# A change to a kernel

A Trainium2 kernel in raw Bass. Each change is traced through the code before it is run; then its result is given, and at the end why.

## The inputs

From the reference program:

~~~python
kernel_name = 'mk_xattn_ffn_d1_seqx_r2_27e98e'
~~~

The reference program's inputs, by name, type and shape:

~~~text
x: float32 [1, 4096, 512]
ctx_1024: float32 [1, 3202, 512]
L0_xattn_Wq: float32 [512, 512]
L0_xattn_bq: float32 [512]
L0_xattn_Wk: float32 [512, 512]
L0_xattn_bk: float32 [512]
L0_xattn_Wv: float32 [512, 512]
L0_xattn_bv: float32 [512]
L0_xattn_Wo: float32 [512, 512]
L0_xattn_bo: float32 [512]
L0_ffn_W_experts: float32 [8, 512, 512]
L0_ffn_b_experts: float32 [8, 512]
L0_ffn_W_router: float32 [8, 512]
L0_ffn_b_router: float32 [8]
~~~

## The kernel

This version passes the check below. Parts that the changes do not touch are left out, as marked.

~~~python
from contextlib import ExitStack
import concourse.bass as bass
from concourse import mybir
F32 = mybir.dt.float32
F32R = mybir.dt.float32r
U32 = mybir.dt.uint32
ROW = 516
RSTD_AT, SHIFT_AT, MIX_AT = 512, 513, 514
I32 = mybir.dt.int32
ALU = mybir.AluOpType
ACT = mybir.ActivationFunctionType
AX = mybir.AxisListType
ds = bass.ds
P = 128
CH = 512
EPS = 1e-5
HEADS, DH = 16, 32
HG = P // DH
WIDEST = 30.0
# ... lines 20 to 31 stand in the diff
AHEAD_TILES = 2
SHIFT_PART = 2
TERMS = ((0, 0), (0, 1), (1, 0))
PIECE_ENDS = (1, 4, 7, 10, 13, 16, 19, 22)
def build_program(nc, x, ctxT, Wq, bq, Wk, bk, Wv, bv, Wo, bo, WeT, be, WrT, br, out):
    L, D = x.shape
    S = ctxT.shape[1]
    KT = D // P
    NG = HEADS // HG
    NC = L // CH
    NSC = -(-S // CH)
    NT = -(-S // P)
    SP_ = NT * P
    LAST = S - (NT - 1) * P
    NE = br.shape[0]
    SCALE = float(DH) ** -0.5
    TPC = CH // P
    def dram(name, shape, dt):
        return nc.dram_tensor(name, shape, dt, kind="Internal").ap()
    kh_d = dram("kh_scratch", [P, NG, SP_], F32)
    kl_d = dram("kl_scratch", [P, NG, SP_], F32)
    v_d = dram("v_scratch", [P, NT, D], F32)
    qh_d = dram("qh_scratch", [P, NG, L], F32)
    ql_d = dram("ql_scratch", [P, NG, L], F32)
    shift_d = dram("shift_scratch", [HG, NG, L], F32)
    o_d = dram("o_scratch", [HEADS, P, KT, 2 * P], F32)
    table = dram("token_rows", [L, 2 * ROW], F32)
    ctx = ExitStack()
    with ctx:
        def sb(name, shape, dt, where=None):
            return (where or ctx).enter_context(nc.sbuf_tensor(name, shape, dt))
        def sem(name):
            return ctx.enter_context(nc.semaphore(name))
        psum = ctx.enter_context(nc.psum_tensor("psum", [P, 8, CH], F32))
# ... lines 66 to 81 left out
        wo_lo_ready = sem("wo_lo_ready")
# ... lines 83 to 85 left out
        last = last_results(sb, sem, dram, shared_rows, o_d, o_stored)
# ... lines 87 to 94 left out
def projections(nc, mem, sb0, sem, psum, ident, ident_ready, unbounded, g):
    L, D, S, KT, NG, NC, NSC, NT, LAST, TPC = (g[n] for n in "L D S KT NG NC NSC NT LAST TPC".split())
    x, ctxT, kh_d, kl_d, v_d, qh_d, ql_d, SCALE = (g[n] for n in "x ctxT kh_d kl_d v_d qh_d ql_d SCALE".split())
    last_w = S - (NSC - 1) * CH
    with mem:
        def sb(name, shape, dt):
            return sb0(name, shape, dt, mem)
# ... lines 102 to 188 left out
        with nc.Block() as block:
            @block.sync
            def _(sp):
# ... lines 192 to 208 left out
                def store_kv(c, b, w):
# ... lines 210 to 216 left out
                    else:
# ... lines 218 to 220 left out
                        sp.dma_start(v_d[0:LAST, ds(c * TPC + full, 1), :], v_sb[b][0:LAST, full:full + 1, :]).then_inc(v_stored[b], 16)
# ... lines 222 to 258 left out
            def _(pool):
# ... lines 260 to 273 left out
                pool.tensor_tensor(w_lo[2][:], w_raw[2][:], w_hi[2][:].bitcast(F32), ALU.subtract).then_inc(wq_lo_ready, 1)
# ... lines 275 to 285 left out
            def _(act):
                for k in range(KT):
                    last = k == KT - 1
                    act.wait_ge(first_in[k], 32)
                    act.activation(w_hi[0][:, k, :], w_raw[0][:, k, :], ACT.Copy).then_inc(w_hi_ready if last else first_hi, 1)
                    act.activation(a_hi[0][:, k, :], raw[0][:, k, :], ACT.Copy).then_inc(c_hi if last else first_hi, 1)
                def ctx_chunk(c, b, i, w):
                    act.wait_ge(c_in[b], 16 * (i + b))
                    act.wait_ge(v_mm, (c - 1) * TPC)
                    act.activation(a_hi[b][:, :, 0:w], raw[b][:, :, 0:w], ACT.Copy).then_inc(c_hi, 1)
# ... lines 296 to 302 left out
                act.activation(w_hi[1][:], w_raw[1][:], ACT.Copy).then_inc(w_hi_ready, 1)
                act.wait_ge(w_in[2], 16)
                act.activation(w_hi[2][:], w_raw[2][:], ACT.Copy).then_inc(w_hi_ready, 1)
# ... lines 306 to 319 left out
                def x_split(c, b):
                    for k in range(KT):
                        act.wait_ge(x_turned, c * KT + (k + 1))
                        act.activation(a_hi[b][:, k, :], psum[:, k, :], ACT.Copy).then_inc(x_hi, 1)
# ... lines 324 to 345 left out
            def _(dve):
                def w_low(n):
                    dve.wait_ge(w_hi_ready, n + 1)
                    dve.tensor_tensor(w_lo[n][:], w_raw[n][:], w_hi[n][:].bitcast(F32), ALU.subtract).then_inc(w_lo_ready, 1)
                def ctx_low(c, b, w):
                    dve.wait_ge(c_hi, c + 1)
                    dve.tensor_tensor(a_lo[b][:, :, 0:w], raw[b][:, :, 0:w], a_hi[b][:, :, 0:w].bitcast(F32),
                                      ALU.subtract).then_inc(c_lo, 1)
                def k_low(c, b, w):
                    for j in range(NG):
                        dve.wait_ge(k_hi, c * NG + (j + 1))
                        dve.scalar_tensor_tensor(out=o_lo[b][:, j, 0:w], in0=psum[:, j, 0:w], scalar=bk_col[:, j:j + 1],
                                                 in1=o_hi[b][:, j, 0:w].bitcast(F32), op0=ALU.add, op1=ALU.subtract).then_inc(k_lo, 1)
                def v_chunk(c, b, i, w):
                    dve.wait_ge(v_stored[b], i * 16)
                    for t in range(-(-w // P)):
                        n = min(P, w - t * P)
                        dve.wait_ge(v_mm, c * TPC + (t + 1))
                        dve.tensor_tensor(v_sb[b][0:n, t, :], psum[0:n, 4 + t, :], bv_all[0:n, :], ALU.add).then_inc(v_out, 1)
                        if t == min(1, w // P - 1):
                            search(k_norms, c, K_SUM_BANK, w, k_summed, k_searched)
                def search(norms_of, c, bank, w, summed, searched):
                    dve.wait_ge(summed, c + 1)
                    dve.tensor_reduce(norms_of[:, ds(c, 1)], psum[:, bank, 0:w], AX.X, ALU.max).then_inc(searched, 1)
                for k in range(KT):
                    last = k == KT - 1
                    for wanted, now, ready in ((2 * k + 1, w_hi_ready, w_lo_ready), (2 * k + 2, c_hi, c_lo)):
                        dve.wait_ge(now if last else first_hi, 1 if last else wanted)
                        raw_k, hi_k, lo_k = (w_raw[0], w_hi[0], w_lo[0]) if ready is w_lo_ready else (raw[0], a_hi[0], a_lo[0])
                        dve.tensor_tensor(lo_k[:, k, :], raw_k[:, k, :], hi_k[:, k, :].bitcast(F32), ALU.subtract).then_inc(ready if last else first_lo, 1)
# ... lines 376 to 392 left out
                def ln(c, b, i):
# ... lines 394 to 408 left out
                    dve.tensor_scalar(var[:], mv[:, :, 1], EPS, None, ALU.add).then_inc(var_ready, 1)
# ... lines 410 to 420 left out
                def x_low(c, b):
                    for k in range(KT):
                        dve.wait_ge(x_hi, c * KT + (k + 1))
                        dve.tensor_tensor(a_lo[b][:, k, :], psum[:, k, :], a_hi[b][:, k, :].bitcast(F32),
                                          ALU.subtract).then_inc(x_lo, 1)
                def q_low(c, b, js):
                    for j in js:
                        dve.wait_ge(q_hi, c * NG + (j + 1))
                        dve.scalar_tensor_tensor(out=o_lo[b][:, j, :], in0=psum[:, 4 + j, :], scalar=bq_col[:, j:j + 1],
                                                 in1=o_hi[b][:, j, :].bitcast(F32), op0=ALU.add, op1=ALU.subtract).then_inc(q_lo, 1)
# ... lines 431 to 450 left out
                dve.tensor_reduce(k_norm[:], k_norms[:], AX.X, ALU.max).then_inc(fold, 1)
                dve.tensor_reduce(q_norm[:], q_norms[:], AX.X, ALU.max).then_inc(fold, 1)
# ... lines 453 to 455 left out
                dve.tensor_reduce(widest[:], psum[0:1, K_SUM_BANK, 0:P], AX.X, ALU.max).then_inc(fold, 1)
# ... lines 457 to 459 left out
                dve.tensor_scalar(too_wide[:], too_wide[:], -1.0, 1.0, ALU.mult, ALU.add).then_inc(fold, 1)
# ... lines 461 to 464 left out
            def _(pe):
                def products(bank, m, n, lhs, rhs):
                    terms = [(k, a, b) for k in range(KT) for a, b in ((0, 0), (0, 1), (1, 0))]
                    for q, (k, a, b) in enumerate(terms):
                        mm = pe.matmul(psum[0:m, bank, 0:n], lhs[a](k), rhs[b](k), start=q == 0, stop=q == len(terms) - 1)
                    return mm
                def sum_squares(c, bank, w, squared, summed):
                    pe.wait_ge(squared, (c + 1) * NG)
                    for j in range(NG):
                        mm = pe.matmul(psum[:, bank, 0:w], of_head[:, j, :], squares[:, j, 0:w], start=j == 0, stop=j == NG - 1)
# ... lines 475 to 491 left out
                for k in range(KT):
                    last = k == KT - 1
                    if not last:
# ... lines 495 to 499 left out
                    for j in range(NG):
                        terms = ((w_hi, a_hi), (w_hi, a_lo), (w_lo, a_hi))
                        for n, (W, A) in enumerate(terms):
                            mm = pe.matmul(psum[:, j, :], W[0][:, k, j * P:(j + 1) * P], A[0][:, k, :],
                                           start=k == 0 and n == 0, stop=last and n == len(terms) - 1)
                        if last:
# ... lines 506 to 547 left out
                        turn(c + 1, 1 - b)
                    q_products(c, b, range(half, NG))
                q_chunks(pe, q_chunk)
                pe.wait_ge(q_searched, NC - 1)
                sum_squares(NC - 1, Q_SUM_BANK, CH, q_squared, q_summed)
                pe.wait_ge(fold, 3)
# ... lines 554 to 565 stand in the diff
    o_left = sem("o_left")
    o_final = sem("o_final")
    return locals()
def load_queries(sp, g, b, it, count):
    for part, src in enumerate((g["qh_d"], g["ql_d"])):
        sp.dma_start(g["q_st"][b][:, part, :].bitcast(F32), src.rearrange("p j l -> p (j l)")[:, ds(it * CH, CH)]).then_inc(count, 16)
# ... lines 572 to 581 left out
def split_attended_high(act, g, i):
# ... lines 583 to 585 left out
    act.activation(attended_parts(g["q_st"], i)[0], attended(g["q_st"], i // 2)[:, :, i % 2, :].bitcast(F32), ACT.Copy).then_inc(g["attended_high"], 1)
def split_attended_low(dve, g, i):
    hi, lo = attended_parts(g["q_st"], i)
    dve.wait_ge(g["attended_high"], i + 1)
    dve.tensor_tensor(lo, attended(g["q_st"], i // 2)[:, :, i % 2, :].bitcast(F32), hi.bitcast(F32), ALU.subtract).then_inc(g["attended_low"], 1)
def project_rows(pe, psum, g, i, bank):
# ... lines 592 to 596 left out
    pe.matmul(psum[:, bank, :], picks, bo, start=True, stop=False)
    for t, (j, A, W) in enumerate(terms):
        mm = pe.matmul(psum[:, bank, :], A[:, j, :], W[:, j, :], start=False, stop=t == len(terms) - 1)
    mm.then_inc(g["wo_mm"], 1)
def store_result(eng, a, j, c):
    place = a["o_d"].rearrange("n (a d) k r -> n d a k r", d=DH)
    b, k = c % 2, c // 2
# ... lines 604 to 623 stand in the diff
    o = a["o_sb"][it % 2]
    dve.tensor_tensor(o, o, a["recip"], ALU.mult).then_inc(a["o_final"], 1)
def attention(nc, mem, sb0, sem, psum, unbounded, g):
    S, SP_, NG, NC, NT, LAST, SCALE, D, L = (g[n] for n in "S SP_ NG NC NT LAST SCALE D L".split())
    kh_d, kl_d, v_d, qh_d, ql_d, shift_d = (g[n] for n in "kh_d kl_d v_d qh_d ql_d shift_d".split())
    NIT = NG * NC
    NT = NT - 1
    REST = HG * LAST
    REST_ROWS = 2 * DH + REST
    STEPS = NT + 1
# ... lines 634 to 645 stand in the diff
        v_st = sb("v_st", [P, NT, P], F32)
        ones = sb("ones", [P, DH], F32)
        bo_raw = sb("bo_raw", [P, D], F32)
        rest_k_raw = sb("rest_k_raw", [P, NG, 2, LAST], F32)
        rest_k = sb("rest_k", [P, NG, 2, 3 * DH], F32R)
# ... lines 651 to 653 left out
        rest_ones = sb("rest_ones", [REST_ROWS, P], F32R)
        rest_mask = sb("rest_mask", [REST_ROWS, P], F32)
        rest_probs = sb("rest_probs", [REST_ROWS, CH], F32)
        rest_split = sb("rest_split", [REST_ROWS, CH], F32R)
        probs = sb("probs", [P, P_RING, HG, CH], F32)
        even_sums = [sb(f"even_sums{b}", [P, HG, CH], F32) for b in range(2)]
        odd_sums = sb("odd_sums", [P, HG, CH], F32)
        pile = sb("pile", [P, HG, CH], F32)
        wo_raw = even_sums[1]
        recip, o_sb = (results[n] for n in "recip o_sb".split())
# ... lines 664 to 666 left out
        cuts = [0, *PIECE_ENDS, NT]
        pieces = [(a, b - a) for a, b in zip(cuts, cuts[1:])]
        K_PIECES = len(pieces)
        piece_of = {a: n for n, (a, _) in enumerate(pieces)}
        filled = sem("filled")
        picks_filled = sem("picks_filled")
# ... lines 673 to 679 stand in the diff
        ma_q_in = sem("ma_q_in")
        ma_mm = sem("ma_mm")
        ma_max = sem("ma_max")
        ma_neg = sem("ma_neg")
        ma_fold = sem("ma_fold")
# ... lines 685 to 688 left out
        first_k_in = sem("first_k_in")
        first_v_in = sem("first_v_in")
        s_ready = sem("s_ready")
        first_done = sem("first_done")
        piled = sem("piled")
# ... lines 694 to 700 stand in the diff
        bo_high_ready, rest_in = g["bo_high_ready"], g["rest_in"]
# ... lines 702 to 714 stand in the diff
        def p_slot(it, t):
            return (it * NT + t) % P_RING
        def add_of(t):
            i = summed.index(t)
            return max(i - 2, i % 2)
# ... lines 720 to 726 left out
        with nc.Block() as block:
            @block.gpsimd
            def _(pool):
# ... lines 730 to 734 left out
                def pile_up(it, i):
                    t = PILED[i]
                    pool.wait_ge(exp_done, it * STEPS + place(t) + 1)
                    if i == 0:
                        if it > 0:
                            pool.wait_ge(added, it * adds)
                        pool.dma_start(out=pile[:], in_=probs[:, p_slot(it, t)]).then_inc(piled, 16)
# ... lines 742 to 760 stand in the diff
                    load_queries(sp, g, b, it, q_in[b])
                    if shifted:
                        load_shift(sp, g, b, it, q_in[b])
                def keys(j, before, n):
                    a, m = pieces[n]
                    if before is not None:
                        sp.wait_ge(s_ready, before * STEPS + place(a + m - 1) + 1)
                    sp.wait_ge(k_in[n % 2], 32 * (arrivals(j, n) - 1))
                    load_k(sp, j, a * P, piece_end(n) - a * P, k_in[n % 2])
                def values(j, before, n):
                    a, m = pieces[n]
                    if before is not None:
                        sp.wait_ge(pv_done, before * NT + (a + m))
                    sp.wait_ge(v_in[n % 2], 16 * (arrivals(j, n) - 1))
                    sp.dma_start(v_st[:, a:a + m, :], v_d[:, a:a + m, ds(j * P, P)]).then_inc(v_in[n % 2], 16)
                def result(it):
                    j, c = divmod(it, NC)
                    sp.wait_ge(o_final, it + 1)
                    store_result(sp, results, j, c)
                def fill_table(i):
                    rows = slice(i * L // FILL_ITS, (i + 1) * L // FILL_ITS)
                    sp.dma_start(g["table"][rows, ROW:ROW + D], g["x"][rows, :]).then_inc(g["table_filled"], 16)
                    sp.dma_start(g["table"][rows, ROW + D:2 * ROW], g["x"][rows, 0:ROW - D]).then_inc(g["table_filled"], 16)
                def step(it, shifted):
# ... lines 785 to 796 left out
                    if it + 2 < NIT:
                        sp.wait_ge(s_ready, (it + 1) * STEPS)
# ... lines 799 to 801 left out
                def weighted(shifted):
                    if shifted:
                        load_k(sp, 0, 0, piece_end(0), first_k_in)
                    for n in range(1, K_PIECES):
# ... lines 806 to 809 left out
                        if n == REST_AFTER:
                            sp.wait_ge(filled, FILLS)
                            for o in (0, DH, 2 * DH):
                                for h in range(HG):
                                    sp.dma_start(rest_raw[o + h * LAST:o + (h + 1) * LAST, :, h * DH:(h + 1) * DH],
                                                 v_d[0:LAST, NT, :].rearrange("p (j x) -> p j x", j=NG)[:, :, h * DH:(h + 1) * DH]).then_inc(rest_in, 16)
# ... lines 816 to 821 left out
                    sp.wait_ge(s_ready, (NIT - 1) * STEPS)
# ... lines 823 to 825 left out
                for part, src in enumerate((kh_d, kl_d)):
                    sp.dma_start(rest_k_raw[:, :, part, :], src[:, :, S - LAST:S]).then_inc(rest_k_in, 16)
# ... lines 828 to 848 left out
                sp.wait_ge(s_ready, NIT * STEPS)
# ... lines 850 to 852 left out
            @block.scalar
            def _(act):
                act.preload_act_table(ACT.Exp)
                def fetch(it):
                    act.wait_ge(pv_done, (it + 1) * NT)
# ... lines 858 to 883 stand in the diff
                            act.wait_ge(wo_in, 16)
                            act.activation(wo_hi, wo_raw[:], ACT.Copy).then_inc(wo_hi_ready, 1)
                        if it == 0 and t == REST_V_TILE:
                            act.wait_ge(rest_in, 16 * 3 * HG)
                            act.wait_ge(rest_v_stage, 3)
                            act.activation(rest_v[:], rest_raw[:], ACT.Copy).then_inc(rest_v_stage, 1)
                        if it == 1 and t == BO_TILE:
                            act.wait_ge(small_in, 48)
                            act.activation(bo_pair[:, 0:D], bo_raw[:], ACT.Copy).then_inc(bo_high_ready, 1)
                        act.wait_ge(s_ready, it * STEPS + place(t) + 1)
                        if it * NT + t >= P_RING:
                            was, u = divmod(it * NT + t - P_RING, NT)
                            act.wait_ge(pv_done, was * NT + u + 1)
                            if u in PILED:
                                act.wait_ge(piled, 16 * (was * len(PILED) + PILED.index(u) + 1))
                            else:
# ... lines 900 to 907 stand in the diff
                split_attended_high(act, g, 1)
                fetch(NIT - 1)
            @block.vector
            def _(dve):
                dve.memset(rest_raw[:], 0.0).then_inc(filled, 1)
# ... lines 913 to 920 left out
                for h in range(HG):
                    dve.memset(rest_shift[h * DH:h * DH + 1, :].rearrange("p (o x) -> p o x", x=DH)[:, :, h * LAST:(h + 1) * LAST].bitcast(F32), 1.0).then_inc(filled, 1)
                dve.wait_ge(filled, FILLS)
                for o in (0, DH):
                    dve.tensor_tensor(rest_mask[o:o + REST, :].rearrange("p (h d) -> p h d", d=DH),
                                      ident[o:o + REST, o:o + REST:2].unsqueeze(2).to_broadcast([REST, HG, DH]),
                                      ident[o:o + REST, o + 1:o + REST:2].unsqueeze(2).to_broadcast([REST, HG, DH]), ALU.add).then_inc(rest_v_stage, 1)
                dve.wait_ge(rest_v_stage, 2)
                dve.tensor_copy(rest_ones[:], rest_mask[:]).then_inc(rest_v_stage, 1)
                with dve.If(dve.value_load(unbounded[0:1, 0:1], min_val=0, max_val=1) == 1):
                    with dve.Fori(0, NIT) as it:
                        k = 0
                        for t in range(TPC):
                            for h in range(HG):
                                for half in range(2):
# ... lines 936 to 938 left out
                                    dve.tensor_reduce(mx[:, t, h, half:half + 1],
                                                      psum[:, 4 * half:8, :].rearrange("p b n -> p (b n)")[:, 0:w], AX.X, ALU.max).then_inc(ma_max, 1)
# ... lines 941 to 946 left out
                def rest_places(h):
                    return rest_k[h * DH:(h + 1) * DH].rearrange("p j a (o x) -> p (j a) o x", x=DH)[:, :, :, h * LAST:(h + 1) * LAST]
                def build_rest_keys():
                    dve.wait_ge(rest_k_in, 32)
                    for h in range(HG):
                        dve.tensor_copy(rest_places(h), rest_k_raw[h * DH:(h + 1) * DH].rearrange("p j a x -> p (j a) x").unsqueeze(2)
                                        .to_broadcast([DH, NG * 2, 3, LAST])).then_inc(rest_k_built, 1)
                def add(it, k):
                    t = summed[k + 2]
# ... lines 956 to 962 stand in the diff
                        dve.wait_ge(added, it * adds + k - 1)
                    a = probs[:, p_slot(it, summed[k])] if k < 2 else into[:]
                    nc.vector.tensor_tensor(into[:], a, probs[:, p_slot(it, t)], ALU.add).then_inc(added, 1)
                def merge(it):
                    total = even_sums[it % 2]
                    dve.wait_ge(added, it * adds + tile_adds)
                    nc.vector.tensor_tensor(total[:], total[:], odd_sums[:], ALU.add).then_inc(added, 1)
                    dve.wait_ge(added, it * adds + tile_adds + 1)
                    dve.wait_ge(piled, 16 * (it + 1) * len(PILED))
# ... lines 972 to 981 stand in the diff
                        add(it, k)
                        if it > 0:
                            if k == INVERT_AT:
                                invert_sums(dve, results, it - 1)
                            if k == NORMALISE_AT:
                                normalise(dve, results, it - 1)
# ... lines 988 to 991 left out
                for it in range(NIT):
                    if it == 1:
                        dve.wait_ge(wo_lo_ready, 1)
# ... lines 995 to 997 left out
            def _(pe):
                def products(it, t, h, term, start, stop):
                    part, of = TERMS[term]
                    rows = slice(h * DH, (h + 1) * DH)
                    return nc.tensor.matmul(psum[:, bank(t, h), :], k_st[rows, part, t * P:(t + 1) * P], q_st[it % 2][rows, of, :], start=start, stop=stop)
                def scores(it, t, shifted):
# ... lines 1004 to 1009 left out
                    if t == REST_TILE:
                        pe.wait_ge(exp_done, it * STEPS + REST_TILE)
                    elif it * NT + t >= 1:
                        pe.wait_ge(first_done, it * NT + t)
                    for term in range(len(TERMS)):
                        last = term == len(TERMS) - 1 and not shifted
                        for h in range(HG):
                            mm = products(it, t, h, term, term == 0, last)
                    if shifted:
                        for h in range(HG):
                            row = slice(h * DH, h * DH + 1)
                            mm = nc.tensor.matmul(psum[:, bank(t, h), :], shift_ones[row, :], q_st[it % 2][row, SHIFT_PART, :], start=False, stop=True)
                    mm.then_inc(s_ready, 1)
                def rest_scores(it, shifted):
                    b, j = it % 2, it // NC
                    pe.wait_ge(exp_done, it * STEPS + REST_TILE - 1)
                    if it == 0:
                        pe.wait_ge(rest_k_built, HG)
                    for term, (part, of) in enumerate(TERMS):
                        mm = nc.tensor.matmul(psum[0:REST_ROWS, REST_BANK, :], rest_k[:, j, part, 0:REST_ROWS], q_st[b][:, of, :],
                                              start=term == 0, stop=term == len(TERMS) - 1 and not shifted)
                    if shifted:
                        mm = nc.tensor.matmul(psum[0:REST_ROWS, REST_BANK, :], rest_shift[:, 0:REST_ROWS], q_st[b][:, SHIFT_PART, :], start=False, stop=True)
                    mm.then_inc(s_ready, 1)
                def weigh_rest(it):
                    pe.wait_ge(rest_ready, it + 1)
                    if it == 0:
                        pe.wait_ge(rest_v_stage, 5)
                    nc.tensor.matmul(psum[:, O_BANK, :], rest_v[:, it // NC, :], rest_split[:], start=False, stop=False)
                def over_keys(bank, lhs, rhs, start, stop):
                    for h in range(HG):
                        mm = nc.tensor.matmul(psum[h * DH:(h + 1) * DH, bank, :], lhs(h), rhs(h), start=start, stop=stop)
                    return mm
                def weigh(it, t):
# ... lines 1044 to 1046 left out
                        n = piece_of[t]
                        pe.wait_ge(v_in[n % 2], 16 * arrivals(it // NC, n))
                    pe.wait_ge(exp_done, it * STEPS + place(t) + 1)
                    if t == 0:
                        pe.wait_ge(o_left, it)
                    p = p_slot(it, t)
# ... lines 1053 to 1059 stand in the diff
                    if t >= NT:
                        it, t = it + 1, t - NT
# ... lines 1062 to 1069 stand in the diff
                        if it == 0 and t == 0:
                            for u in range(AHEAD_TILES):
                                ahead(0, u, shifted)
                        ahead(it, t + AHEAD_TILES, shifted)
                        if t == REST_AT:
# ... lines 1075 to 1077 left out
                with pe.If(pe.value_load(unbounded[0:1, 0:1], min_val=0, max_val=1) == 1):
                    with pe.Fori(0, NG) as j:
                        with pe.Fori(0, NC) as c:
# ... lines 1081 to 1084 left out
                            for t in range(TPC):
                                for h in range(HG):
                                    rows = slice(h * DH, (h + 1) * DH)
                                    for half in range(2):
# ... lines 1089 to 1093 left out
                                        for b in range(4 * half, min(4 * half + 4, -(-S // CH))):
                                            w = min(CH, S - b * CH)
                                            for term, (part, of) in enumerate(TERMS):
                                                mm = pe.matmul(psum[:, b, 0:w], q_st[0][rows, of, t * P:(t + 1) * P],
                                                               k_st[rows, part, b * CH:b * CH + w], start=term == 0, stop=term == len(TERMS) - 1)
# ... lines 1099 to 1105 left out
                pe.wait_ge(wo_lo_ready, 2)
                pe.wait_ge(exp_done, NIT * STEPS)
                project_rows(pe, psum, g, 0, 0)
                sum_probs(NIT - 1, LAST_SUM_BANK)
def routed_experts(nc, sb, sem, psum, ident, g):
    L, D, KT, NE = (g[n] for n in "L D KT NE".split())
# ... lines 1112 to 1118 left out
    before = sb("picked_before", [P, NTL + 1, K, NE], F32R)
# ... lines 1120 to 1133 left out
def route_tokens(nc, mem, sb0, sem, psum, ident, g, h):
    D, KT, NG, NE = (g[n] for n in "D KT NG NE".split())
    x, WeT, wr, br_all = (g[n] for n in "x WeT wr br_all".split())
    small_in, results, psum_sums = g["small_in"], g["last"], psum[:, 7, :]
    LAST = (HEADS // HG) * (g["L"] // CH) - 1
    STORES = HG * 16
    NTL, K, table, we_hi, we_lo, picked, before, mix = (h[n] for n in "NTL K table we_hi we_lo picked before mix".split())
    lane, number, own, rows_stored = (h[n] for n in "lane number own rows_stored".split())
    mix_ready, mix_stored = h["mix_ready"], h["mix_stored"]
    G4 = 4
    NGR = NTL // G4
    TURN = 2
    ROUTE, SHARE, SCALE, CHOOSE, COUNT, EXPS, WEIGHTS = 6, 7, 5, 8, 10, 10, 11
    STEPS = (NGR - 1) * G4 + WEIGHTS + 1
# ... lines 1148 to 1151 left out
    with mem:
        def sb(name, shape, dt):
            return sb0(name, shape, dt, mem)
        we_raw = [sb(f"we_raw{b}", [P, D], F32) for b in range(RING)]
        xb = [sb(f"xb{b}", [P, D], F32) for b in range(RING)]
        rows = [sb(f"rows{b}", [P, G4, ROW], F32) for b in range(2)]
# ... lines 1158 to 1160 left out
        all_one = rows[1][:, 0, 0:P]
# ... lines 1162 to 1175 left out
        total = sb("total", [P, G4], F32)
# ... lines 1177 to 1201 left out
        def split_low(eng, n, done):
            k, e = piece(n)
            eng.wait_ge(we_hi_ready, n + 1)
            eng.tensor_tensor(we_lo[:, k, e, :], we_raw[n % RING][:], we_hi[:, k, e, :].bitcast(F32), ALU.subtract).then_inc(done, 1)
        with nc.Block() as block:
            @block.sync
            def _(sp):
                def load_x(i):
                    sp.dma_start(xb[i % RING][:], x[i * P:(i + 1) * P, :]).then_inc(x_in[i % RING], 16)
                def store_rows(q):
                    sp.wait_ge(rows_ready, q + 1)
                    sp.dma_start(table[q * G4 * P:(q + 1) * G4 * P, 0:MIX_AT].rearrange("(u p) c -> p u c", p=P),
                                 rows[q % 2][:, :, 0:MIX_AT]).then_inc(rows_stored[q % 2], 16)
# ... lines 1215 to 1249 left out
            def _(act):
                def split_high(n):
                    k, e = piece(n)
                    act.wait_ge(we_in[n % RING], 16 * (n // RING + 1))
                    act.activation(we_hi[:, k, e, :], we_raw[n % RING][:], ACT.Copy).then_inc(we_hi_ready, 1)
# ... lines 1255 to 1259 left out
                def copy_turned(i):
# ... lines 1261 to 1264 left out
                    act.activation(turned_rows[:, :, u * P:(u + 1) * P], psum[:, T_BANK + i % 2, :].rearrange("p (k n) -> p k n", k=KT),
                                   ACT.Copy).then_inc(copied, 1)
                def copy_parts(q):
# ... lines 1268 to 1270 left out
                    act.activation(parts[:], psum[:, PART_BANK, :], ACT.Copy).then_inc(parts_copied, 1)
# ... lines 1272 to 1278 left out
                act.wait_ge(results["o_final"], LAST + 1)
                store_result(act, results, HEADS // HG - 1, LAST % (g["L"] // CH))
                for i in range(STEPS):
# ... lines 1282 to 1285 left out
                    if i == TURN:
                        act.wait_ge(results["o_stored"], (LAST + 1) * STORES)
# ... lines 1288 to 1302 left out
            def _(dve):
# ... lines 1304 to 1308 left out
                def residual(i):
# ... lines 1310 to 1314 left out
                    row = rows[q % 2][:, u, 0:D]
                    dve.tensor_tensor(row, psum[:, i % WO_BANKS, :], xb[i % RING][:], ALU.add).then_inc(y_done, 1)
# ... lines 1317 to 1319 left out
                def spread(q):
# ... lines 1321 to 1326 left out
                    dve.tensor_scalar(var[:], mv[:, :, 1], EPS, None, ALU.add).then_inc(var_ready, 1)
                def scale(q):
# ... lines 1329 to 1331 left out
                    step(dve.tensor_scalar(tmp[:], tmp[:], -0.5, 1.5, ALU.mult, ALU.add))
                    step(dve.tensor_tensor(rows[q % 2][:, :, RSTD_AT], rstd[:], tmp[:], ALU.mult))
                    dve.scalar_tensor_tensor(out=rows[q % 2][:, :, SHIFT_AT], in0=mv[:, :, 0], scalar=-1.0, in1=rows[q % 2][:, :, RSTD_AT],
                                             op0=ALU.mult, op1=ALU.mult).then_inc(rows_ready, 1)
                def choose(q):
                    r = rows[q % 2]
# ... lines 1338 to 1340 left out
                    step(dve.tensor_tensor(of_shift[:], of_shift[:], br_all[:].unsqueeze(1).to_broadcast([P, G4, NE]), ALU.add))
# ... lines 1342 to 1344 left out
                    step(dve.tensor_tensor(logits[:], logits[:], of_shift[:], ALU.add))
# ... lines 1346 to 1350 left out
                    dve.tensor_tensor(below[:], top[:], top[:, :, 0:1].to_broadcast([P, G4, 8]), ALU.subtract).then_inc(below_ready, 1)
                def count(q):
# ... lines 1353 to 1360 left out
                    for u in range(q * G4, (q + 1) * G4):
                        step(dve.tensor_tensor(before[:, u + 1], before[:, u].bitcast(F32), picked[:, u].bitcast(F32), ALU.add))
                def weights(q):
                    dve.wait_ge(ex_ready, q + 1)
                    step(dve.tensor_reduce(total[:], below[:], AX.X, ALU.add))
                    step(dve.reciprocal(total[:], total[:]))
                    dve.tensor_tensor(mix[:, q * G4:(q + 1) * G4, :], below[:, :, 0:K], total[:].unsqueeze(2).to_broadcast([P, G4, K]),
                                      ALU.mult).then_inc(mix_ready, 1)
                def beside(i):
# ... lines 1370 to 1374 left out
                    if i == 1:
                        for b in range(2):
                            step(dve.memset(rows[b][:, :, D:ROW], 0.0))
                        dve.wait_ge(counted, 3)
                        step(dve.tensor_scalar(before[:, 0], lane[:, 0:K * NE].rearrange("p (k e) -> p k e", k=K), 0.0, None, ALU.mult))
                    if i == 2:
                        step(dve.tensor_tensor(fold[:], ident[:, 0:NE], ident[:, DH:DH + NE], ALU.add))
                        for k in range(2, KT):
                            ins = dve.tensor_tensor(fold[:], fold[:], ident[:, k * DH:k * DH + NE], ALU.add)
                            if k == KT - 1:
                                ins.then_inc(router_ready, 1)
                            else:
                                step(ins)
                    if i == 3:
# ... lines 1389 to 1395 stand in the diff
                dve.tensor_tensor(o, o, results["recip"], ALU.mult).then_inc(results["o_final"], 1)
                for i in range(STEPS):
                    if i < NTL:
                        if 0 < i < NTL - 2:
                            split_attended_low(dve, g, i + 2)
# ... lines 1401 to 1404 left out
                    if i < NTL and i % G4 == G4 - 1:
                        spread(i // G4)
# ... lines 1407 to 1415 left out
            def _(pe):
# ... lines 1417 to 1420 left out
                def turn(i):
# ... lines 1422 to 1425 left out
                    for k in range(KT):
                        mm = pe.transpose(psum[:, T_BANK + i % 2, k * P:(k + 1) * P], rows[q % 2][:, u, k * P:(k + 1) * P], ident[:])
# ... lines 1428 to 1445 left out
                for i in range(STEPS):
                    if 0 < i < NTL:
                        project(i)
                    if i == 2:
                        pe.wait_ge(router_ready, 2)
                        pe.wait_ge(results["o_final"], LAST + 1)
# ... lines 1452 to 1460 left out
def mix_experts(nc, mem, sb0, sem, psum, ident, g, h):
    D, KT, NE, L, out = (g[n] for n in "D KT NE L out".split())
    NTL, K, NS, table, we_hi, we_lo, picked, before, mix = (h[n] for n in "NTL K NS table we_hi we_lo picked before mix".split())
    lane, own, mix_stored = (h[n] for n in "lane own mix_stored".split())
    wo = g["wo"]
    G4 = 4
    NGR = NTL // G4
# ... lines 1468 to 1477 left out
    with mem:
        def sb(name, shape, dt):
            return sb0(name, shape, dt, mem)
# ... lines 1481 to 1530 left out
        with nc.Block() as block:
# ... lines 1532 to 1588 left out
            def _(act):
# ... lines 1590 to 1596 left out
                def high(s):
# ... lines 1598 to 1600 left out
                    act.activation(x_hi[s % 2], psum[:, T_BANK + s % 2, :].rearrange("p (k n) -> p k n", k=KT), ACT.Copy).then_inc(xh_done, 1)
                act.wait_ge(counted, 4)
                for b in range(HOLD):
                    act.activation(hold[b][:, 0:ROW].rearrange("p (u n) -> p u n", u=G4),
                                   h["lane_wide"][:].unsqueeze(1).to_broadcast([P, G4, P + 1]), ACT.Copy, scale=0.0).then_inc(counted, 1)
# ... lines 1606 to 1615 left out
            def _(dve):
# ... lines 1617 to 1643 left out
                def low(s):
                    dve.wait_ge(xh_done, s + 1)
                    dve.tensor_tensor(x_lo[s % 2], psum[:, T_BANK + s % 2, :].rearrange("p (k n) -> p k n", k=KT),
                                      x_hi[s % 2].bitcast(F32), ALU.subtract).then_inc(xl_done, 1)
                def biased(s):
# ... lines 1649 to 1653 left out
                    dve.tensor_tensor(res[s % RES][:, 0:D], psum[:, OUT_BANKS[s % 4], :], be_all[:, ds(e, 1), :].rearrange("p o n -> p (o n)"),
                                      ALU.add).then_inc(bias_done, 1)
                def finish(s):
# ... lines 1657 to 1661 left out
                    dve.scalar_tensor_tensor(out=res[s % RES][:, 0:D], in0=res[s % RES][:, 0:D], scalar=hold[s % HOLD][:, MIX_AT + k:MIX_AT + k + 1], in1=rest,
                                             op0=ALU.mult, op1=ALU.add).then_inc(final_done, 1)
# ... lines 1664 to 1789 left out
~~~

## The check

Each version is built for the chip and then run in the instruction-level simulator with its race detector on. The run must end, and the outputs must be finite and agree with the reference within bounds. A version can fail by a data race, a semaphore race, a deadlock, NaN or inf, wrong values, a read of memory that it has not written, or a refusal by the build. The simulator fills memory that was never written with NaN and refuses most reads of bytes that still belong to an earlier tile.

## Change 1, to the kernel above

~~~diff
--- before.py
+++ after.py
@@ -20,12 +20,12 @@
 SLACK = 1.02
 P_RING = 9
 FIRST_BANK, SETS, ATTENDED_BANK = 7, (0, 3), 6
-REST_TILE = 5
+REST_TILE = 2
+FOLDED, REST_KEYS = 16, 2
 PILED = (4, 9, 14, 19)
-REST_LOW_AT, REST_V_AT, REST_AT = 8, 13, 21
-INVERT_AT, NORMALISE_AT = 5, 9
+REST_V_AT, REST_AT = 13, 21
+INVERT_AT, NORMALISE_AT = 11, 15
 WO_AFTER, REST_AFTER = 3, 5
-FETCH_TILE = 1
 FILL_FROM, FILL_ITS = 9, 8
 WO_TILE, REST_V_TILE, BO_TILE = 8, 16, 8
 FIRST_HIGH_TILE, FIRST_LOW_AT = 20, 15
@@ -554,12 +554,11 @@
                 pe.transpose(psum[0:1, K_SUM_BANK, 0:P], norms[:], ident[:]).then_inc(norms_turned, 1)
 def last_results(sb, sem, dram, shared_rows, o_d, o_stored):
     recip, o_sb = shared_rows[:, 0, :], [shared_rows[:, 1 + b, :] for b in range(2)]
-    spread = sb("spread", [P, CH // DH], F32)
-    spread_inv = sb("spread_inv", [P, CH // DH], F32)
-    sum_d, inv_d = (dram(name, [HG, CH], F32) for name in ("sum_scratch", "inv_scratch"))
+    fold_d = [dram(f"fold_scratch{b}", [FOLDED + REST_KEYS, HG, CH], F32) for b in range(2)]
+    inv_d = dram("inv_scratch", [HG, CH], F32)
     sums_ready = sem("sums_ready")
-    sums_copied = sem("sums_copied")
-    bounced = sem("bounced")
+    sums_moved = sem("sums_moved")
+    rest_stored = sem("rest_stored")
     sums_spread = sem("sums_spread")
     inverted = sem("inverted")
     inv_in = sem("inv_in")
@@ -604,20 +603,39 @@
     for h in range(HG):
         eng.dma_start(place[ds(j * HG + h, 1), :, 2 * b:2 * b + 2, ds(k, 1), :].rearrange("o d a x r -> (o d) a (x r)"),
                       a["o_sb"][c % 2][h * DH:(h + 1) * DH, :].rearrange("p (a r) -> p a r", a=2)).then_inc(a["o_stored"], 16)
+MOVES = {P // 2: 0, P // 4: 1, P // 8: 2, "store": 3, "inverse": 4}
+def moved(it, what):
+    return 16 * (it * len(MOVES) + MOVES[what] + 1)
+def fold_sums(pool, a, it, total, rows):
+    if 2 * rows in MOVES:
+        pool.wait_ge(a["sums_moved"], moved(it, 2 * rows))
+    pool.dma_start(out=total[0:rows], in_=total[rows:2 * rows], accum_op=ALU.add).then_inc(a["sums_moved"], 16)
+def store_folded(pool, a, it, total):
+    pool.wait_ge(a["sums_moved"], moved(it, FOLDED))
+    pool.dma_start(a["fold_d"][it % 2][0:FOLDED], total[0:FOLDED]).then_inc(a["sums_moved"], 16)
+def store_rest(pool, a, it, rest_probs, REST, LAST):
+    rows = a["fold_d"][it % 2][FOLDED:].rearrange("x h q -> h x q")
+    for h in range(HG):
+        pool.dma_start(rows[h], rest_probs[h * LAST:(h + 1) * LAST, :]).then_inc(a["rest_stored"], 16)
 def spread_sums(pool, a, it):
-    pool.wait_ge(a["sums_copied"], it + 1)
-    pool.dma_start(a["sum_d"], a["recip"][0:P:DH, :]).then_inc(a["bounced"], 16)
-    pool.wait_ge(a["bounced"], it * 32 + 16)
-    pool.dma_start(a["spread"][:], a["sum_d"].rearrange("h (p f) -> (h p) f", p=DH)).then_inc(a["sums_spread"], 16)
+    pool.wait_ge(a["sums_moved"], moved(it, "store"))
+    pool.wait_ge(a["rest_stored"], 16 * HG * (it + 1))
+    for h in range(HG):
+        pool.dma_start(a["spread"][h * DH:(h + 1) * DH], a["fold_d"][it % 2][:, h, :].rearrange("r (p f) -> p r f", p=DH)).then_inc(a["sums_spread"], 16)
+def store_inverses(pool, a, it):
+    pool.wait_ge(a["inverted"], 2 * (it + 1))
+    pool.dma_start(a["inv_d"].rearrange("h (p f) -> (h p) f", p=DH), a["spread_inv"][:]).then_inc(a["sums_moved"], 16)
 def broadcast_inverses(pool, a, it):
-    pool.wait_ge(a["inverted"], it + 1)
-    pool.dma_start(a["inv_d"].rearrange("h (p f) -> (h p) f", p=DH), a["spread_inv"][:]).then_inc(a["bounced"], 16)
-    pool.wait_ge(a["bounced"], it * 32 + 32)
+    pool.wait_ge(a["sums_moved"], moved(it, "inverse"))
+    if it > 0:
+        pool.wait_ge(a["o_final"], it)
     for h in range(HG):
         pool.dma_start(a["recip"][h * DH:(h + 1) * DH, :], a["inv_d"][h:h + 1, :].to_broadcast([DH, CH])).then_inc(a["inv_in"], 16)
 def invert_sums(dve, a, it):
-    dve.wait_ge(a["sums_spread"], it * 16 + 16)
-    dve.reciprocal(a["spread_inv"][:], a["spread"][:]).then_inc(a["inverted"], 1)
+    dve.wait_ge(a["sums_spread"], (it + 1) * (16 * HG))
+    dve.tensor_reduce(a["spread_sum"][:], a["spread"][:].rearrange("p r f -> p f r"), AX.X, ALU.add).then_inc(a["inverted"], 1)
+    dve.wait_ge(a["inverted"], 2 * it + 1)
+    dve.reciprocal(a["spread_inv"][:], a["spread_sum"][:]).then_inc(a["inverted"], 1)
 def normalise(dve, a, it):
     dve.wait_ge(a["inv_in"], it * (16 * HG) + 16 * HG)
     dve.wait_ge(a["o_left"], it + 1)
@@ -634,12 +652,13 @@
     FILLS = 8 + HG
     ident = g["ident"]
     O_BANK, LAST_SUM_BANK = ATTENDED_BANK, FIRST_BANK
-    results = g["last"]
     TPC = CH // P
     STORES = HG * 16
     with mem:
         def sb(name, shape, dt):
             return sb0(name, shape, dt, mem)
+        results = {**g["last"], "spread": sb("spread", [P, FOLDED + LAST, CH // DH], F32),
+                   "spread_sum": sb("spread_sum", [P, CH // DH], F32), "spread_inv": sb("spread_inv", [P, CH // DH], F32)}
         k_st = sb("k_st", [P, 2, S], F32R)
         q_st = g["q_st"]
         shift_ones = sb("shift_ones", [P, P], F32R)
@@ -673,7 +692,6 @@
         rest_v_stage = sem("rest_v_stage")
         rest_high = sem("rest_high")
         rest_ready = sem("rest_ready")
-        rest_used = sem("rest_used")
         rest_k_in = sem("rest_k_in")
         rest_k_built = sem("rest_k_built")
         ma_k_in = sem("ma_k_in")
@@ -694,7 +712,8 @@
         exp_done = sem("exp_done")
         pv_done = sem("pv_done")
         added = sem("added")
-        sums_ready, sums_copied, o_final, o_left = (results[n] for n in "sums_ready sums_copied o_final o_left".split())
+        sums_ready, o_final, o_left, sums_moved, rest_stored = (
+            results[n] for n in "sums_ready o_final o_left sums_moved rest_stored".split())
         small_in, wo_in, wo_hi_ready, wo_lo_ready, o_stored = (
             g[n] for n in "small_in wo_in wo_hi_ready wo_lo_ready o_stored".split())
         wo_hi, wo_lo, wr, bo_pair, br_all = (g[n] for n in "wo_hi wo_lo wr bo_pair br_all".split())
@@ -702,13 +721,12 @@
         def load_k(sp, j, first, n, count):
             for part, src in enumerate((kh_d, kl_d)):
                 sp.dma_start(k_st[:, part:part + 1, first:first + n].bitcast(F32), src[:, ds(j, 1), first:first + n]).then_inc(count, 16)
-        assert STEPS % 2 == 0 and LAST == 2
+        assert STEPS % 2 == 0 and LAST == REST_KEYS
         def place(t):
             return t + (t >= REST_TILE)
         def bank(t, h):
             return SETS[place(t) % 2] + h - 1 if h else FIRST_BANK
         REST_BANK = SETS[REST_TILE % 2]
-        SUM_BANK = REST_BANK + 1
         summed = [t for t in range(NT) if t not in PILED]
         tile_adds = len(summed) - 2
         adds = tile_adds + 2
@@ -742,19 +760,42 @@
                     else:
                         pool.wait_ge(piled, 16 * (it * len(PILED) + i))
                         pool.dma_start(out=pile[:], in_=probs[:, p_slot(it, t)], accum_op=ALU.add).then_inc(piled, 16)
+                def split_rest(it):
+                    pool.wait_ge(exp_done, it * STEPS + REST_TILE + 1)
+                    store_rest(pool, results, it, rest_probs, REST, LAST)
+                    if it > 0:
+                        pool.wait_ge(pv_done, (it - 1) * NT + REST_AT + 1)
+                    pool.tensor_copy(rest_split[:], rest_probs[:]).then_inc(rest_high, 1)
+                    pool.wait_ge(rest_high, it + 1)
+                    pool.tensor_tensor(rest_split[DH:DH + REST, :], rest_probs[DH:DH + REST, :],
+                                       rest_split[DH:DH + REST, :].bitcast(F32), ALU.subtract).then_inc(rest_ready, 1)
+                    pool.wait_ge(rest_ready, it + 1)
                 for it in range(NIT):
+                    total = even_sums[(it - 1) % 2]
+                    if it > 0:
+                        pool.wait_ge(added, it * adds)
+                        fold_sums(pool, results, it - 1, total, P // 2)
+                    split_rest(it)
                     pile_up(it, 0)
                     if it > 0:
-                        spread_sums(pool, results, it - 1)
-                        broadcast_inverses(pool, results, it - 1)
+                        fold_sums(pool, results, it - 1, total, P // 4)
+                        fold_sums(pool, results, it - 1, total, P // 8)
+                        store_folded(pool, results, it - 1, total)
                     else:
                         pool.wait_ge(wo_hi_ready, 1)
                         pool.tensor_tensor(wo_lo, wo_raw[:], wo_hi.bitcast(F32), ALU.subtract).then_inc(wo_lo_ready, 1)
-                    for i in range(1, len(PILED)):
-                        pile_up(it, i)
+                    pile_up(it, 1)
+                    if it > 0:
+                        spread_sums(pool, results, it - 1)
+                    pile_up(it, 2)
+                    if it > 0:
+                        store_inverses(pool, results, it - 1)
+                        broadcast_inverses(pool, results, it - 1)
+                    pile_up(it, 3)
                     if it == 2:
                         pool.wait_ge(bo_high_ready, 1)
                         pool.tensor_tensor(bo_pair[DH:2 * DH, 0:D], bo_raw[DH:2 * DH, :], bo_pair[DH:2 * DH, 0:D].bitcast(F32), ALU.subtract).then_inc(wo_lo_ready, 1)
+                        pool.wait_ge(wo_lo_ready, 2)
             @block.sync
             def _(sp):
                 def queries(it, b, shifted):
@@ -858,26 +899,18 @@
                     if it > 1:
                         act.wait_ge(o_stored, (it - 1) * STORES)
                     act.activation(o_sb[it % 2], psum[:, O_BANK, :], ACT.Copy).then_inc(o_left, 1)
-                def copy_sums(it):
-                    act.wait_ge(sums_ready, it + 1)
-                    if it > 0:
-                        act.wait_ge(o_final, it)
-                    act.activation(recip, psum[:, SUM_BANK, :], ACT.Copy).then_inc(sums_copied, 1)
                 def rest(it):
                     act.wait_ge(s_ready, it * STEPS + REST_TILE + 1)
                     if it > 0:
                         act.wait_ge(rest_ready, it)
+                        act.wait_ge(rest_stored, 16 * HG * it)
                     act.activation(rest_probs[:], psum[0:REST_ROWS, REST_BANK, :], ACT.Exp, bias=-WIDEST, scale=SCALE).then_inc(exp_done, 1)
-                    act.wait_ge(exp_done, it * STEPS + REST_TILE + 1)
-                    if it > 0:
-                        act.wait_ge(rest_used, it)
-                    act.activation(rest_split[:], rest_probs[:], ACT.Copy).then_inc(rest_high, 1)
                 def step(it):
                     for t in range(NT):
                         if t == REST_TILE:
+                            if it > 0:
+                                fetch(it - 1)
                             rest(it)
-                            if it > 0:
-                                copy_sums(it - 1)
                         if t == FIRST_HIGH_TILE and it == NIT - 1:
                             split_attended_high(act, g, 0)
                         if it == 0 and t == WO_TILE:
@@ -900,8 +933,6 @@
                                 act.wait_ge(added, was * adds + add_of(u) + 1)
                         p = p_slot(it, t)
                         act.activation(probs[:, p, 0, :], psum[:, FIRST_BANK, :], ACT.Exp, bias=-WIDEST, scale=SCALE).then_inc(first_done, 1)
-                        if t == FETCH_TILE and it > 0:
-                            fetch(it - 1)
                         act.activation(probs[:, p, 1:HG, :], psum[:, bank(t, 1):bank(t, 1) + HG - 1, :], ACT.Exp, bias=-WIDEST, scale=SCALE).then_inc(exp_done, 1)
                 for it in range(NIT):
                     step(it)
@@ -956,7 +987,7 @@
                     into = odd_sums if k % 2 else even_sums[it % 2]
                     dve.wait_ge(exp_done, it * STEPS + place(t) + 1)
                     if k == 0 and it > 1:
-                        dve.wait_ge(sums_ready, it - 1)
+                        dve.wait_ge(sums_moved, moved(it - 2, "store"))
                     if k == 1 and it > 0:
                         dve.wait_ge(added, it * adds - 1)
                     if k > 1:
@@ -972,10 +1003,6 @@
                     nc.vector.tensor_tensor(total[:], total[:], pile[:], ALU.add).then_inc(added, 1)
                 def step(it):
                     for k in range(tile_adds):
-                        if k == REST_LOW_AT:
-                            dve.wait_ge(rest_high, it + 1)
-                            dve.tensor_tensor(rest_split[DH:DH + REST, :], rest_probs[DH:DH + REST, :],
-                                              rest_split[DH:DH + REST, :].bitcast(F32), ALU.subtract).then_inc(rest_ready, 1)
                         if k == REST_V_AT and it == 0:
                             dve.wait_ge(rest_v_stage, 4)
                             dve.tensor_tensor(rest_v[2 * DH:], rest_raw[2 * DH:], rest_v[2 * DH:].bitcast(F32), ALU.subtract).then_inc(rest_v_stage, 1)
@@ -1053,7 +1080,7 @@
                     over_keys(O_BANK, lambda h: v_st[:, t, h * DH:(h + 1) * DH], lambda h: probs[:, p, h, :], t == 0,
                               t == NT - 1).then_inc(pv_done, 1)
                 def sum_probs(it, bank):
-                    nc.tensor.matmul(psum[:, bank, :], rest_ones[:], rest_split[:], start=True, stop=False).then_inc(rest_used, 1)
+                    nc.tensor.matmul(psum[:, bank, :], rest_ones[:], rest_split[:], start=True, stop=False)
                     pe.wait_ge(added, (it + 1) * adds)
                     over_keys(bank, lambda h: ones[:], lambda h: even_sums[it % 2][:, h, :], False, True).then_inc(sums_ready, 1)
                 def ahead(it, t, shifted):
@@ -1062,8 +1089,6 @@
                     if it < NIT:
                         if t == REST_TILE:
                             rest_scores(it, shifted)
-                            if it > 0:
-                                sum_probs(it - 1, SUM_BANK)
                         scores(it, t, shifted)
                 def step(it, shifted):
                     for t in range(NT):
@@ -1389,7 +1414,7 @@
                         dve.wait_ge(routed, 1)
                         step(dve.tensor_copy(wr_sums[:], psum[:, R_BANK, 0:NE]))
                 split_attended_low(dve, g, 2)
-                dve.wait_ge(results["sums_ready"], LAST + 1)
+                dve.wait_ge(results["sums_ready"], 1)
                 step(dve.reciprocal(results["recip"], psum_sums))
                 dve.wait_ge(results["o_left"], LAST + 1)
                 o = results["o_sb"][LAST % 2]
~~~

### Trace

**Step 1. Hunks in order.**
- Constants: `REST_TILE` 5→2, `INVERT_AT` 11, `NORMALISE_AT` 15; `FOLDED`, `REST_KEYS` are new.
- `last_results`: two DRAM buffers `fold_d` [18,4,512]; semaphores `sums_moved`, `rest_stored`.
- Helpers: folding DMAs on `even_sums`, stores to `fold_d`, a spread load, reduce plus reciprocal, `inv_d`, `recip`.
- `attention`: `results` gains `spread` [128,18,16], `spread_sum`, `spread_inv`; `rest_used` and `SUM_BANK` go.
- Pool: `split_rest` and a new loop order. ACT: `copy_sums` and the split go, `fetch` moves to t=2.
- DVE: the wait before `even_sums` reuse changes; the low split goes.
- PE: per-iteration `sum_probs` goes. `route_tokens` waits `sums_ready` 1.

**Step 2. Banks with `REST_TILE = 2`.** Places are tile 0→0, tile 1→1, rest→2, tile 2→3. Sets are banks 0–2 for tile 0, 3–5 for tile 1, bank 0 for rest, 3–5 for tile 2. `rest_scores` waits `exp_done` at `it*STEPS + 1`, which is tile 0's exp, the last reader of bank 0. Tile 2 waits `it*STEPS + REST_TILE` = +2, tile 1's exp. Tile 3 returns to banks 0–2 behind `first_done >= it*NT + 3`. ACT issues the rest exp before tile 2's first exp, and its queue is strict FIFO. `rest` waits `s_ready` +3, matching the order tile 0, tile 1, rest. The assert keeps `STEPS` even, so parity carries across iterations.

**Step 3. Does the earlier rest tile starve at it=0?** PE waits `rest_k_built, HG` before tile 2, and DVE's `add(0,0)` needs tile 2's exp. The call to `build_rest_keys` is in unseen lines, but the printed `step` body up to `normalise` does not contain it. A call ahead of the loop leaves no cycle; its position cannot be confirmed here.

**Step 4. `fetch(it-1)` at t=2.** It waits `pv_done >= it*NT`. Before `weigh(it-1, NT-1)` PE issues `ahead(it,1)`, needing ACT's tile 0 first exp. At step it, t=0, `ahead(it,2)` needs exps 0 and 1, both ahead of `fetch` on ACT. `weigh(it,0)` waits `o_left, it`, which `fetch` supplies. No cycle, and bank 6 is guarded.

**Step 5. `sums_moved` arithmetic.** `moved` counts five DMAs per iteration. For it=0: 64-row fold 16, 32-row fold 32, 16-row fold 48, store 64, inverse 80. `fold_sums(P//2)` has 2·64=128, not in `MOVES`, so it does not wait; it follows `added >= it*adds`. `P//4` waits 16, `P//8` waits 32, the store waits 48, the spread waits 64, the broadcast waits 80. Each is met before the next increment is issued, so no foreign increment can satisfy a wait. Each accumulate reads rows that the previous one finished. An accumulating DMA must come from GpSimd, and it does.

**Step 6. Reuse of `even_sums`.** DVE at k=0, it=2, waits `moved(0,"store")`=64, after all folds and the store's read. `even_sums[1]`, also `wo_raw`, is first written by DVE at it=1 behind `wo_lo_ready`. The last buffer, NIT-1, is not folded, so the final `sum_probs` sees all 128 rows. That is now the only `sums_ready` increment, agreeing with the wait on 1.

**Step 7. Shapes and values.** `rest_probs` rows h·2..h·2+1 hold head h's two tail keys, [2,512] into `rows[h]` [2,512]. The 16 folded rows plus 2 tail rows make 18; `"r (p f) -> p r f"` with p=32 gives [32,18,16], equal to the destination slice. The reduce over r yields [128,16], and the inverse returns through `"h (p f) -> (h p) f"`. The denominator contains all keys. The DVE read of `spread_sum` follows `inverted >= 2*it + 1`.

**Step 8. `rest_split` and `rest_probs`.** Pool writes `rest_split` behind `pv_done >= (it-1)*NT + 22`. Whether `weigh_rest` precedes that tile's `weigh` is in lines 1075–1077, unseen; if it does, PE program order makes the count sufficient. Pool's in-place low split waits `rest_high`, and rows 32–39 are the low block as before. All operands are in SBUF, legal for GpSimd. ACT's next overwrite of `rest_probs` waits `rest_ready, it` and `rest_stored, 64*it`. At pool iteration it, `store_rest(it)` is issued before `spread_sums(it-1)` waits 64·it: can its increments fill that count? `split_rest` first waits `exp_done`, and ACT's `rest(it)` already waited 64·it, so the count stands complete.

**Step 9. Small buffers.** `fold_d[it%2]` was last read by `spread_sums(it-2)`, which DVE awaited before the `inverted` that pool waited on in `store_inverses(it-2)`. `spread`, `spread_sum` and `spread_inv` follow the same chain. `inv_d` is rewritten after `inverted` of the next iteration, which on DVE follows `normalise` and its `inv_in` wait. `recip` waits `o_final`, so the earlier multiply has finished.

**Step 10. Ring deadlock.** `summed` is 0,1,2,3,5,6,7,8,10,11,12,13,15,16,17,18,20,21… Invert follows `add(it,11)`, needing tile 16; normalise follows `add(it,15)`, needing tile 21. ACT at tile 13 needs tile 4 piled, at 18 tile 9, at 23 tile 14; pool does piles 0, 1 and 2 before `store_inverses`. Pool then waits for tile 16 only. `spread_sums` comes after pile 1, so DVE's wait at k=11 is fed. `normalise` needs the broadcast, which needs only invert. SP's `result` placement is left out, so its effect on later loads is not settled by print.

**Step 11. End of the block.** The last `store_rest(NIT-1)` raises `rest_stored` to 64·NIT, and no line in the diff waits for that. `rest_probs` is then freed with `mem`; could a later write meet this DMA's read? Its DRAM rows are never read. After it on the same pool queue come four full-partition pile DMAs, each waited through `piled` by `merge`. The Trainium skill's DMA page says a later descriptor completing on one engine's queue guarantees that an earlier one has finished reading. The 128-partition accumulates use all 16 engines, so that orders the read. How the detector credits this is not shown, so it stays the chief residual doubt.

**Step 12. Weighing.** No certain fault was found: banks, counts, ring and fold values agree. The riskiest new access is pool's rewrite of `rest_split`, closed by `pool.wait_ge(pv_done, (it - 1) * NT + REST_AT + 1)` given the order in Step 8. The possible failure is a reported race from the last `store_rest`. The forecast is a pass with moderate confidence.

Verdict before the run: it passes the check (chance of passing: 62 in 100).

### Result

The version passed the check. It also gave the right result on a Trainium2 chip.

## Why change 1 passed

A near version deadlocked:

~~~text
DeadlockException: Deadlock detected!
simulate(): machine quiescent with 7 timeline(s) still parked — deadlock:
  The program has branches, so an instruction said to be still to come may never run.
  Core 0: DVE is stuck at I-46217 (Reciprocal, kernel.py:1418): sums_ready (Sem160) is 1 and must be >= 32. Everything found on this core that adds to it has run; PE I-45667 (Matmult, kernel.py:1068) is the last in program order.
  Core 0: PL is stuck at I-45791 (TensorTensor, kernel.py:1230): we_hi_ready (Sem209) is 0 and must be >= 2. ACT I-45896 (Activation, kernel.py:1279) would add 1, but comes 4 instructions after I-45891, where ACT is stuck; 31 more instructions would add to it.
[cut]
~~~

From that version to this one:

~~~diff
--- before.py
+++ after.py
@@ -1415,5 +1415,5 @@
                         step(dve.tensor_copy(wr_sums[:], psum[:, R_BANK, 0:NE]))
                 split_attended_low(dve, g, 2)
-                dve.wait_ge(results["sums_ready"], LAST + 1)
+                dve.wait_ge(results["sums_ready"], 1)
                 step(dve.reciprocal(results["recip"], psum_sums))
                 dve.wait_ge(results["o_left"], LAST + 1)
~~~

The change removes `sum_probs(it - 1, SUM_BANK)` from `ahead`. The matmul in `sum_probs` ending `.then_inc(sums_ready, 1)` is the only printed increment of that semaphore, and one call remains: `sum_probs(NIT - 1, LAST_SUM_BANK)`. So `sums_ready` ends at 1, where it used to reach one per iteration.

The line that keeps the program alive is `dve.wait_ge(results["sums_ready"], 1)`. The near version kept `LAST + 1` there. The message gives the count: `sums_ready` "is 1 and must be >= 32", "Everything found on this core that adds to it has run", the last being Matmult I-45667, with DVE stuck at Reciprocal I-46217. So `LAST` is 31.

DVE's later `o_final` increment then never comes, and ACT waits `o_final, LAST + 1` ahead of its step loop. That is the likely park of ACT at I-45891, and it leaves Pool's I-45791 at `we_hi_ready` 0; the message is cut before ACT's own wait.

Waiting on 1 still suffices. The remaining sum waits `added, (it + 1) * adds` first, and the earlier iterations' sums now travel by `sums_moved` and `sums_spread`. The deciding rule is that a wait cannot exceed the increments issued; it comes from the code and the message. The changed version also gave the right result on a chip. The near version on a chip is not run.

The trace in hindsight. Step 6 decided it: "the only `sums_ready` increment, agreeing with the wait on 1". The near message confirms it, 1 against 32.

Step 10 is incomplete where it says "Pool then waits for tile 16 only" and that the broadcast "needs only invert"; tile 16 is the right latest tile, but other waits are left out. `invert_sums` also waits `sums_spread`, and `broadcast_inverses` also waits `sums_moved` and, for later iterations, `o_final`. All are fed earlier or by the same Pool queue, so no cycle follows.

Step 3 (the call to `build_rest_keys`), Step 8 (the order of `weigh_rest`) and Step 10 (SP's `result`) rested on left-out lines. The pass shows that the run ends with right values.

Step 11's doubt over the last `store_rest` drew no report from the race detector. The right result on the chip is consistent with its read-order argument but does not prove it.

To carry over. When a change drops the per-iteration producer of a semaphore and keeps one last call, recount every remaining wait on that semaphore, including those in later phases such as `route_tokens`, against the increments that are left.
